# A change to a kernel

A Trainium2 kernel in raw Bass. Each change is traced through the code before it is run; then its result is given, and at the end why.

## The inputs

From the reference program:

~~~python
kernel_name = 'mk_recurrent_d1_jaxref_r4_39b83b'
_drawn_inputs = setup_inputs
def setup_inputs(seed: int=0):
    np.random.seed(seed)
    _w = jnp.asarray
    def _L0_attn_setup():
        import jax, jax.numpy as jnp
        import numpy as np
        import math
        DIM = 256
        HEADS = 16
        HEAD_DIM = DIM // HEADS
        B, N = (1, 1024)
        key = jax.random.key(seed)
        k1, k2, k3, k4 = jax.random.split(key, 4)
        content = jax.random.normal(k1, (B, N, DIM), dtype=jnp.float32)
        Wq = jnp.eye(DIM, dtype=jnp.float32) + 0.02 * jax.random.normal(k2, (DIM, DIM), dtype=jnp.float32)
        Wk = jnp.eye(DIM, dtype=jnp.float32) + 0.02 * jax.random.normal(k3, (DIM, DIM), dtype=jnp.float32)
        Wv = jnp.eye(DIM, dtype=jnp.float32) + 0.02 * jax.random.normal(k4, (DIM, DIM), dtype=jnp.float32)
        return {'content': content, 'Wq': Wq, 'Wk': Wk, 'Wv': Wv}
    _L0_attn_in = _L0_attn_setup()
    def _L0_ffn_setup():
        import jax, jax.numpy as jnp
        import numpy as np
        BLOCK = 16
        _GRID = jnp.array([0.0, 0.5, 1.0, 1.5, 2.0, 3.0, 4.0, 6.0], dtype=jnp.float32)
        _MID = jnp.array([0.25, 0.75, 1.25, 1.75, 2.5, 3.5, 5.0], dtype=jnp.float32)
        def fp4_quant_dequant(x):
            shape = x.shape
            xb = x.reshape(shape[:-1] + (shape[-1] // BLOCK, BLOCK))
            scale = jnp.max(jnp.abs(xb), axis=-1, keepdims=True) / 6.0
            scale = jnp.maximum(scale, jnp.float32(1e-12))
            xn = xb / scale
            idx = jnp.searchsorted(_MID, jnp.abs(xn))
            q = _GRID[idx] * jnp.sign(xn) * scale
            return q.reshape(shape)
        def fp4_linear(x, w):
            xq = fp4_quant_dequant(x)
            wq = fp4_quant_dequant(w)
            return jnp.einsum('bsk,nk->bsn', xq, wq)
        key = jax.random.key(seed)
        k1, k2, k3, k4 = jax.random.split(key, 4)
        H, I = (256, 704)
        x = jax.random.normal(k1, (4, 1024, H), dtype=jnp.float32)
        w_gate = jax.random.normal(k2, (I, H), dtype=jnp.float32) * 0.02
        w_up = jax.random.normal(k3, (I, H), dtype=jnp.float32) * 0.02
        w_down = jax.random.normal(k4, (H, I), dtype=jnp.float32) * 0.02
        return {'x': x, 'w_gate': w_gate, 'w_up': w_up, 'w_down': w_down}
    _L0_ffn_in = _L0_ffn_setup()
    _d = {'L0_attn_content': _L0_attn_in['content'], 'L0_attn_Wq': _L0_attn_in['Wq'], 'L0_attn_Wk': _L0_attn_in['Wk'], 'L0_attn_Wv': _L0_attn_in['Wv'], 'L0_ffn_w_gate': _L0_ffn_in['w_gate'], 'L0_ffn_w_up': _L0_ffn_in['w_up'], 'L0_ffn_w_down': _L0_ffn_in['w_down']}
    _x0 = _d['L0_attn_content']
    _d['L0_attn_content'] = jax.random.normal(jax.random.fold_in(jax.random.key(seed), 1), (4, 2048, 256), dtype=_x0.dtype)
    del _x0
    return _d
def setup_inputs(seed=0):
    import zlib
    import numpy as np
    out = dict(_drawn_inputs(seed))
    spreads = {}
    factors = {'L0_attn_Wq': 8.0,
     'L0_attn_Wk': 8.0,
     'L0_attn_Wv': 8.0,
     'L0_ffn_w_gate': 8.0,
     'L0_ffn_w_up': 8.0,
     'L0_ffn_w_down': 8.0}
    for name, (base, spread) in spreads.items():
        noise = np.random.default_rng([zlib.crc32(name.encode()), seed]).standard_normal(out[name].shape)
        drawn = base * np.exp(spread * noise) if base else spread * noise
        out[name] = jnp.asarray(drawn.astype(out[name].dtype))
    for name, factor in factors.items():
        out[name] = (out[name] * factor).astype(out[name].dtype)
    return out
~~~

## The kernel

This version passes the check below. Parts that the changes do not touch are left out, as marked.

~~~python
from contextlib import ExitStack
import concourse.bass as bass
from concourse import mybir
ALU = mybir.AluOpType
ACT = mybir.ActivationFunctionType
AX = mybir.AxisListType
F32 = mybir.dt.float32
BF16 = mybir.dt.bfloat16
I32 = mybir.dt.int32
P = 128
HEADS = 16
QB = 16
EPS = 1e-5
SCALE_FLOOR = 1e-12
EXPONENT = 0x7F800000
HALF_STEP = 1.5 * 2.0 ** 22
TIES_DOWN = 1.0 - 2.0 ** -22
class Shapes:
    def __init__(self, content, w_gate):
        self.B, self.N, self.D = content.shape
        self.FF = w_gate.shape[0]
        self.TOKENS = self.B * self.N
        self.TILES = self.TOKENS // P
        self.QT = self.N // P
        self.HD = self.D // HEADS
        self.DC = self.D // P
        self.FFC = -(-self.FF // P)
        self.FFR = self.FF - (self.FFC - 1) * P
        self.HALF = self.FF // 2
        self.BH = self.B * HEADS
def split_blocks(ap):
    return ap.rearrange("p (b e) -> p b e", e=QB)
def per_block(ap):
    return ap.unsqueeze(2).to_broadcast([ap.shape[0], ap.shape[1], QB])
def prepare(nc, s, t, dram):
    with ExitStack() as ctx:
        def sb(name, shape, dt):
            return ctx.enter_context(nc.sbuf_tensor(name, shape, dt))
        def sem(name):
            return ctx.enter_context(nc.semaphore(name))
        D, FF, FFC, FFR, DC = s.D, s.FF, s.FFC, s.FFR, s.DC
        GU = FFC * D
        WIDE = 2 * GU + DC * FF
# ... lines 44 to 51 left out
        turned = [ctx.enter_context(nc.psum_tensor(f"w_turned{i}", [P, 8 * P], F32)) for i in range(4)]
# ... lines 53 to 68 left out
        def _(sp):
            sp.wait_ge(pads_zeroed, 2)
            for src, dst in ((dram["w_gate"], gate_raw), (dram["w_up"], up_raw)):
                sp.dma_start(dst[:, 0:FFC - 1, :], src[0:(FFC - 1) * P, :].rearrange("(r p) k -> p r k", p=P)).then_inc(w_loaded, 16)
                sp.dma_start(dst[0:FFR, FFC - 1, :], src[(FFC - 1) * P:FF, :]).then_inc(w_loaded, 16)
            sp.dma_start(down_raw, dram["w_down"].rearrange("(r p) k -> p r k", p=P)).then_inc(w_loaded, 16)
            for b in range(s.B):
                sp.dma_start(t["xg"][:, b * s.QT * D:(b + 1) * s.QT * D].rearrange("p (i d) -> p i d", d=D),
                             dram["x"][b].rearrange("(i p) d -> p i d", p=P)).then_inc(x_loaded[b], 16)
            for w in range(3):
                sp.dma_start(t["w_qkv"][:, w], dram["w_qkv"][w].rearrange("(c p) n -> p c n", p=P)).then_inc(qkv_loaded, 16)
            sp.wait_ge(qkv_loaded, 48)
        @block.gpsimd
        def _(pool):
            pool.memset(gate_raw[:, FFC - 1, :], 0.0).then_inc(pads_zeroed, 1)
            pool.memset(up_raw[:, FFC - 1, :], 0.0).then_inc(pads_zeroed, 1)
            pool.memset(t["ident"][:], 0.0).then_inc(ident_step, 1)
            pool.memset(t["ident_bf"][:], 0.0).then_inc(ident_step, 1)
            pool.wait_ge(ident_step, 2)
            for m in (t["ident"], t["ident_bf"]):
                pool.affine_select(out=m[:], in_=m[:], compare_op=ALU.not_equal, fill=1.0, base=0,
                                   pattern=[[-1, P]], channel_multiplier=1).then_inc(ident_step, 1)
# ... lines 91 to 93 left out
            def chained(ins):
                nonlocal n
                n += 1
                ins.then_inc(dve_step, 1)
                dve.wait_ge(dve_step, n)
# ... lines 99 to 131 left out
        def turns():
            for w, src in enumerate((gate_raw, up_raw)):
                for c in range(DC):
                    yield ("in", w, c, src)
            for r in range(DC):
                yield ("out", r, None, down_raw)
# ... lines 138 to 152 left out
        def _(act):
            act.wait_ge(var_ready, 1)
            act.activation(tmp[:, 3], tmp[:, 2], ACT.Sqrt).then_inc(root_ready, 1)
            for n, (kind, a, c, src) in enumerate(turns()):
                act.wait_ge(w_turned, n + 1)
                if kind == "in":
                    act.activation(t["w_in"][:, c, a * FF:(a + 1) * FF], turned[n % 4][:, 0:FF], ACT.Copy).then_inc(w_copied, 1)
                else:
                    act.activation(t["w_out"][:, 0:FFC - 1, a * P:(a + 1) * P],
                                   turned[n % 4][:, 0:(FFC - 1) * P].rearrange("p (r n) -> p r n", n=P), ACT.Copy)
                    act.activation(t["w_out"][0:FFR, FFC - 1, a * P:(a + 1) * P],
                                   turned[n % 4][0:FFR, (FFC - 1) * P:FFC * P], ACT.Copy).then_inc(w_copied, 1)
def project(nc, s, t, dram):
    with ExitStack() as ctx:
        def sb(name, shape, dt):
            return ctx.enter_context(nc.sbuf_tensor(name, shape, dt))
        def sem(name):
            return ctx.enter_context(nc.semaphore(name))
        D, DC, HD = s.D, s.DC, s.HD
        TG = 4
        W = TG * P
        STEPS = s.TILES // TG
# ... lines 175 to 179 left out
        ps_x = ctx.enter_context(nc.psum_tensor("ps_x", [P, DC * W], F32))
        ps_qk = [ctx.enter_context(nc.psum_tensor(f"ps_qk{i}", [P, DC * W], F32)) for i in range(2)]
        ps_v = ctx.enter_context(nc.psum_tensor("ps_v", [P, TG * D], F32))
# ... lines 183 to 195 left out
        QSCALE = HD ** -0.5
# ... lines 197 to 268 left out
        def _(pool):
            pool.sem_inc(low_ready, 1)
            with pool.Fori(0, STEPS // 2) as i:
                for p in range(2):
                    g = 2 * i + p
                    for w in range(2):
                        pool.wait_ge(mid_ready, 2 * g + w + 1)
                        pool.tensor_tensor(parts[:, p, w, 2, :], rest[:, w, :], parts[:, p, w, 1, :],
                                           ALU.subtract).then_inc(low_ready, 1)
# ... lines 278 to 293 left out
def feed_forward(nc, s, t, dram):
    with ExitStack() as ctx:
        def sb(name, shape, dt):
            return ctx.enter_context(nc.sbuf_tensor(name, shape, dt))
        def sem(name):
            return ctx.enter_context(nc.semaphore(name))
        D, DC, FF, FFC, FFR, HALF = s.D, s.DC, s.FF, s.FFC, s.FFR, s.HALF
        T = s.TILES
        NX, NH = D // QB, FF // QB
# ... lines 303 to 315 left out
        ps_gate = ctx.enter_context(nc.psum_tensor("ps_gate", [P, 2, 512], F32))
        ps_up = ctx.enter_context(nc.psum_tensor("ps_up", [P, 2, 512], F32))
        ps_x = ctx.enter_context(nc.psum_tensor("ps_fx", [P, 512], F32))
        ps_h = ctx.enter_context(nc.psum_tensor("ps_fh", [P, 8 * P], F32))
        ps_o = ctx.enter_context(nc.psum_tensor("ps_fo", [P, 512], F32))
# ... lines 321 to 340 left out
        def _(dve):
# ... lines 342 to 354 left out
            def steps_of_x(i, p):
                dve.wait_ge(x_scaled, i + 3)
                dve.tensor_scalar(xmagic[:, p].bitcast(I32), xv[:, p].bitcast(I32), EXPONENT, None, ALU.bitwise_and).then_inc(x_magic, 1)
                dve.wait_ge(x_magic, 2 * i + 1)
                dve.tensor_scalar(xmagic[:, p], xmagic[:, p], 1.0, HALF_STEP, ALU.max, ALU.mult).then_inc(x_magic, 1)
            def hidden(i, p):
# ... lines 361 to 365 left out
                dve.wait_ge(h_chain, H0 + HC * i + 1)
                dve.tensor_reduce(hsc[:, p, 0], split_blocks(h[:, p]), AX.X, ALU.max, apply_absolute_value=True).then_inc(h_chain, 1)
                dve.wait_ge(h_chain, H0 + HC * i + 2)
                dve.tensor_scalar(hsc[:, p, 1], hsc[:, p, 0], 1.0 / 6.0, SCALE_FLOOR, ALU.mult, ALU.max).then_inc(h_chain, 1)
                dve.wait_ge(h_chain, H0 + HC * i + 3)
                dve.reciprocal(hsc[:, p, 2], hsc[:, p, 1]).then_inc(h_chain, 1)
                dve.wait_ge(h_chain, H0 + HC * i + 4)
                dve.tensor_scalar(hsc[:, p, 2], hsc[:, p, 2], TIES_DOWN, None, ALU.mult).then_inc(h_chain, 1)
            def steps_of_h(i, p):
                dve.wait_ge(h_scaled, i + 1)
                dve.tensor_scalar(hmagic[:, p].bitcast(I32), h[:, p].bitcast(I32), EXPONENT, None, ALU.bitwise_and).then_inc(h_magic, 1)
                dve.wait_ge(h_magic, 2 * i + 1)
                dve.tensor_scalar(hmagic[:, p], hmagic[:, p], 1.0, HALF_STEP, ALU.max, ALU.mult).then_inc(h_magic, 1)
            def result(i, p):
                dve.wait_ge(out_silu, i + 1)
                dve.tensor_scalar(t["xg"][:, bass.ds(i * D, D)], g_out[:, p], 1.0, None, ALU.mult).then_inc(g_step, 1)
            def step(i, p, x=True, h=True, o=True):
                if x:
                    normalise(i + 1, 1 - p)
                if h:
                    hidden(i, p)
                if x:
                    steps_of_x(i + 1, 1 - p)
                if o:
                    result(i - 1, 1 - p)
                if h:
                    steps_of_h(i, p)
# ... lines 393 to 401 left out
        def _(pool):
            def scale_x(i, p):
                pool.wait_ge(x_chain, XC * i + XC)
                pool.tensor_tensor(split_blocks(xv[:, p]), split_blocks(xn[:, p]), per_block(xsc[:, p, 2]), ALU.mult).then_inc(x_scaled, 1)
            def round_x(i, p):
                pool.wait_ge(x_magic, 2 * i + 2)
                pool.tensor_tensor(xv[:, p], xv[:, p], xmagic[:, p], ALU.add).then_inc(xq_step, 1)
                pool.wait_ge(xq_step, 3 * i + 7)
                pool.tensor_tensor(xv[:, p], xv[:, p], xmagic[:, p], ALU.subtract).then_inc(xq_step, 1)
                pool.wait_ge(xq_step, 3 * i + 8)
                pool.wait_ge(xq_turned, i + 1)
                pool.tensor_tensor(split_blocks(xq[:, p]), split_blocks(xv[:, p]), per_block(xsc[:, p, 1]), ALU.mult).then_inc(xq_step, 1)
            def scale_h(i, p):
                pool.wait_ge(h_chain, H0 + HC * i + HC)
                pool.tensor_tensor(split_blocks(h[:, p]), split_blocks(h[:, p]), per_block(hsc[:, p, 2]), ALU.mult).then_inc(h_scaled, 1)
            def round_h(i, p):
                pool.wait_ge(h_magic, 2 * i + 2)
                pool.tensor_tensor(h[:, p], h[:, p], hmagic[:, p], ALU.add).then_inc(hq_step, 1)
                pool.wait_ge(hq_step, 3 * i + 7)
                pool.tensor_tensor(h[:, p], h[:, p], hmagic[:, p], ALU.subtract).then_inc(hq_step, 1)
                pool.wait_ge(hq_step, 3 * i + 8)
                pool.wait_ge(hq_turned, i + 1)
                pool.tensor_tensor(split_blocks(hq[:, p]), split_blocks(h[:, p]), per_block(hsc[:, p, 1]), ALU.mult).then_inc(hq_step, 1)
            def step(i, p, x=True, h=True, o=True):
                if x:
                    scale_x(i + 1, 1 - p)
                if x:
                    round_x(i + 1, 1 - p)
                if h:
                    scale_h(i, p)
                if h:
                    round_h(i, p)
# ... lines 434 to 444 left out
        def _(pe):
            def turn_x(i, p):
                pe.wait_ge(xq_step, 3 * i + 9)
                pe.wait_ge(xqT_ready, i)
                for c in range(DC):
                    last = pe.transpose(ps_x[:, c * P:(c + 1) * P], xq[:, p, c * P:(c + 1) * P], t["ident"][:])
                last.then_inc(xq_turned, 1)
            def gate_up(i, p):
                pe.wait_ge(xqT_ready, i + 1)
                pe.wait_ge(h_chain, HC * i)
                for w, ps in enumerate((ps_gate, ps_up)):
                    for a in range(2):
                        for c in range(DC):
                            last = pe.matmul(ps[:, a, 0:HALF], xqT[:, p, c * P:(c + 1) * P],
                                             t["w_in"][:, c, (2 * w + a) * HALF:(2 * w + a + 1) * HALF],
                                             start=(c == 0), stop=(c == DC - 1))
                    last.then_inc(up_done, 1)
            def turn_h(i, p):
                pe.wait_ge(hq_step, 3 * i + 9)
                pe.wait_ge(hqT_ready, 2 * i)
                for c in range(FFC):
                    rows = P if c < FFC - 1 else FFR
                    last = pe.transpose(ps_h[0:rows, c * P:(c + 1) * P], hq[:, p, c * P:c * P + rows], t["ident"][:])
                last.then_inc(hq_turned, 1)
            def down(i, p):
                pe.wait_ge(hqT_ready, 2 * i + 2)
                pe.wait_ge(out_silu, i)
                for c in range(FFC):
                    rows = P if c < FFC - 1 else FFR
                    last = pe.matmul(ps_o[:, 0:D], hqT[0:rows, p, c, :], t["w_out"][0:rows, c, :],
                                     start=(c == 0), stop=(c == FFC - 1))
                last.then_inc(out_done, 1)
            def step(i, p, x=True, h=True, o=True):
                if x:
                    turn_x(i + 1, 1 - p)
                if o:
                    turn_h(i - 1, 1 - p)
                if o:
                    down(i - 1, 1 - p)
                if x:
                    gate_up(i + 1, 1 - p)
# ... lines 486 to 495 left out
        def _(act):
            def copy_x(i, p):
                act.wait_ge(xq_turned, i + 3)
                act.wait_ge(up_done, 2 * i)
                act.activation(xqT[:, p], ps_x[:, 0:D], ACT.Copy).then_inc(xqT_ready, 1)
            def gate(i, p):
                act.wait_ge(up_done, 2 * i + 1)
                act.wait_ge(h_chain, HC * i)
                act.activation(gated[:, p].rearrange("p (a n) -> p a n", a=2), ps_gate[:, :, 0:HALF], ACT.Silu).then_inc(gate_silu, 1)
            def copy_h(i, p):
                act.wait_ge(hq_turned, i + 3)
                act.wait_ge(out_done, i)
                act.activation(hqT[:, p, 0:FFC - 1, :], ps_h[:, 0:(FFC - 1) * P].rearrange("p (c n) -> p c n", n=P), ACT.Copy).then_inc(hqT_ready, 1)
                act.activation(hqT[0:FFR, p, FFC - 1, :], ps_h[0:FFR, (FFC - 1) * P:FFC * P], ACT.Copy).then_inc(hqT_ready, 1)
            def result(i, p):
                act.wait_ge(out_done, i + 1)
                act.wait_ge(g_step, i)
                act.activation(g_out[:, p], ps_o[:, 0:D], ACT.Silu).then_inc(out_silu, 1)
            def step(i, p, x=True, h=True, o=True):
                if o:
                    copy_h(i - 1, 1 - p)
                if x:
                    copy_x(i + 1, 1 - p)
                if o:
                    result(i - 1, 1 - p)
                if x:
                    gate(i + 1, 1 - p)
# ... lines 523 to 529 left out
def attention(nc, s, t, dram):
    with ExitStack() as ctx:
        def sb(name, shape, dt):
            return ctx.enter_context(nc.sbuf_tensor(name, shape, dt))
        def sem(name):
            return ctx.enter_context(nc.semaphore(name))
        N, QT, HD, BH, D = s.N, s.QT, s.HD, s.BH, s.D
        PR = 6 * HD
        BANK = 512
        BANKS = N // BANK
        CG = 4
        SLOTS = QT // CG
        BUFS = 3
        PROW = 4
        TB = 3
        qT = [sb(f"qT{n}", [PR + 3, N], BF16) for n in range(BUFS)]
        kT = [sb(f"kT{n}", [PR + 3, N], BF16) for n in range(BUFS)]
        v = sb("v", [P, BUFS, QT, 32], F32)
        negmax = sb("negmax", [P, BUFS, BANKS, QT], F32)
        negall = sb("negall", [P, BUFS, QT], F32)
        nrest = sb("nrest", [P, QT], F32)
        nparts = sb("nparts", [P, P // QT, QT], BF16)
        nrows = sb("nrows", [3 * QT, P], BF16)
        behind = sb("behind", [P, BUFS, BANKS, QT], F32)
        lower = sb("lower", [P, BANKS, QT], F32)
        bsum = sb("bsum", [P, 2, QT], F32)
        probs = sb("probs", [P, PROW, QT, P], F32)
        masked = sb("masked", [P, PROW, 2, P], F32)
        causal = sb("causal", [P, 2, P], F32)
        zeros = sb("zeros", [P, QT], F32)
        ones_17 = sb("ones_17", [P, 32], F32)
        o_sb = sb("o_sb", [P, BANK], F32)
        r_sb = sb("r_sb", [P, SLOTS, CG, 18], F32)
        den = sb("den", [P, SLOTS, CG], F32)
        den_behind = sb("den_behind", [P, BUFS, QT], F32)
        y = sb("y", [P, SLOTS, CG, HD], F32)
        ps_scan = ctx.enter_context(nc.psum_tensor("ps_scan", [P, BANKS * BANK], F32))
        ps_t = [ctx.enter_context(nc.psum_tensor(f"ps_t{n}", [P, BANK], F32)) for n in range(TB)]
        ps_o = ctx.enter_context(nc.psum_tensor("ps_o", [P, BANK], F32))
        order_of_tiles = [0, 1, 4, 15, 5, 14, 6, 13, 7, 12, 8, 11, 9, 10, 2, 3]
        units = []
        for q in order_of_tiles:
            free = (q + 1) * P // BANK
            b = 0
            while b < BANKS:
                n = 2 if b % 2 == 0 and b + 2 <= free else 1
                units.append((q, b, n))
                b += n
        U = len(units)
        def first_behind(u):
            q, b, n = units[u]
            return max((q + 1) * P, b * BANK)
        sums = [first_behind(u) < (units[u][1] + units[u][2]) * BANK for u in range(U)]
        NSUM = sum(sums)
        def owner(u):
            _, b, n = units[u]
            for back in range(u - 1, u - 1 - U, -1):
                _, b2, n2 = units[back % U]
                if b2 < b + n and b < b2 + n2:
                    return back % U, back < 0
        chunks = [(j, a, min(4, QT - a)) for j in range(QT) for a in range(j, QT, 4)]
        K = len(chunks)
        last_chunk = [max(k for k in range(K) if chunks[k][0] == j) for j in range(QT)]
        FROM, ROWS_AT = 10, 3
        order = []
        after = {}
        for j in range(QT):
            after.setdefault(last_chunk[j] + TB, []).append(("apply", j))
        after.setdefault(K + 4, []).append(("copy", 0))
        after.setdefault(K + 7, []).append(("turn", 0))
        after.setdefault(K + 9, []).append(("result", 0))
        after.setdefault(K + 12, []).append(("inverse", 0))
        after.setdefault(K + 15, []).append(("gate", 0))
        for u in range(U):
            order.append(("unit", u, 0))
            if u == ROWS_AT:
                order.append(("rows", 0, 1))
            for k in range(-K, K):
                if u <= FROM + k * U / K < u + 1:
                    now, back = (k, 1) if k >= 0 else (k + K, 2)
                    order += [(what, j, back) for what, j in after.get(now, [])]
                    if back == 1:
                        order += [(what, j, 2) for what, j in after.get(now + K, [])]
                    order.append(("chunk", now, back))
        assert sum(x[0] == "chunk" for x in order) == K and sum(x[0] == "apply" for x in order) == QT
        assert [x[0] for x in order].count("result") == 1
        full = [x for x in order if x[0] in ("rows", "chunk", "turn")]
        FRONT = [x for x in full if x[2] == 1]
        TAIL = [x for x in full if x[2] == 2]
        TK = len(full)
        assert TK % TB == 0 and full[-TB:] == FRONT[-TB:]
        def turn(step, what, k, back):
            known = isinstance(step, int)
            seq = FRONT if known and step == 1 else TAIL if known and step == BH + 1 else full
            at = seq.index((what, k, back))
            own = sum(x[0] != "turn" for x in seq[:at])
            if known and step == 1:
                return at, own, at % TB
            return (len(FRONT) + TK * (step - 2) + at, len(FRONT) + (TK - 1) * (step - 2) + own,
                    (len(FRONT) + at) % TB)
        def turn_before(step, what, k, back):
            known = isinstance(step, int)
            seq = FRONT if known and step == 1 else TAIL if known and step == BH + 1 else full
            at = seq.index((what, k, back)) - TB
            if at >= 0:
                other, at_step = seq[at], step
            elif known and step == 1:
                return None
            else:
                other, at_step = full[at], step - 1
                if known and step == 2:
                    other = FRONT[at]
            return other[0], turn(at_step, *other)[1]
        LOADS = 13
# ... lines 644 to 646 left out
        max_ready = sem("max_ready")
        sum_ready = sem("sum_ready")
        negall_ready = sem("negall_ready")
        split_step = sem("split_step")
# ... lines 651 to 654 left out
        lower_ready = sem("lower_ready")
# ... lines 656 to 661 left out
        NS, NB, NY = 5, 3, 5
        CONSTS = 7 + BUFS
        def start(eng, semaphore, value):
            eng.sem_inc(semaphore, value)
        def wait(eng, semaphore, value):
            if not isinstance(value, int) or value > 0:
                eng.wait_ge(semaphore, value)
        def exists(head):
            return not isinstance(head, int) or 0 <= head < BH
        LOOPS = (BH - 2) // BUFS
        def steps(eng, step):
            def known(i):
                step(i, i % BUFS, [(i - b) // BUFS + 1 for b in range(3)])
            known(0)
            known(1)
            with eng.Fori(0, LOOPS) as j:
                for n in range(BUFS):
                    step(BUFS * j + n + 2, (n + 2) % BUFS, [j + (n + 2 - b) // BUFS + 1 for b in range(3)])
            for i in range(BUFS * LOOPS + 2, BH + 2):
                known(i)
        block = ctx.enter_context(nc.Block())
        @block.sync
        def _(sp):
            def load(i, n):
                b, h = i // HEADS, i % HEADS
                cols, toks = bass.ds(h * HD, HD), bass.ds(b * N, N)
                for r, (q_part, k_part) in enumerate(((0, 0), (0, 1), (0, 2), (1, 0), (1, 1), (2, 0))):
                    for dst, w, part in ((qT[n], 0, q_part), (kT[n], 1, k_part)):
                        sp.dma_start(dst[r * HD:(r + 1) * HD, :], dram["qk"][w, part, cols, toks]).then_inc(loaded[n], 16)
                sp.dma_start(v[:, n], dram["v"][bass.ds(b, 1), bass.ds(h, 1), :, :]
                             .rearrange("a b p (t e) -> (a b p) t e", e=32)).then_inc(loaded[n], 16)
            def rows(i, n):
                sp.wait_ge(turn_read, turn(i + 1, "rows", 0, 1)[1] + 1)
                for part in range(3):
                    sp.dma_start(qT[n][PR + part:PR + part + 1, :].rearrange("o (t q) -> o t q", q=P),
                                 nrows[part * QT:(part + 1) * QT, :]).then_inc(rows_set[n], 16)
            def step(i, n, uses):
                if exists(i - 1):
                    rows(i - 1, (n - 1) % BUFS)
                if exists(i + 1):
                    wait(sp, applied, QT * (i - 1))
                    load(i + 1, (n + 1) % BUFS)
# ... lines 704 to 706 left out
        def _(pool):
            start(pool, behind_step, 1)
            start(pool, y_step, NY)
            pool.memset(behind[:], 0.0).then_inc(consts, 1)
            pool.memset(negmax[:], 1e30).then_inc(consts, 1)
            pool.memset(zeros[:], 0.0).then_inc(consts, 1)
            pool.memset(causal[:], 1.0).then_inc(consts, 1)
# ... lines 714 to 722 left out
            def split(i, n):
                at = NS * i
                neg = negall[:, n, :]
                pool.wait_ge(negall_ready, i + 1)
                wait(pool, lower_ready, i)
                pool.tensor_tensor(nparts[:, 0, :], neg, zeros[:], ALU.add).then_inc(split_step, 1)
                pool.wait_ge(split_step, at + 1)
                pool.tensor_tensor(nrest[:], neg, nparts[:, 0, :], ALU.subtract).then_inc(split_step, 1)
                pool.wait_ge(split_step, at + 2)
                pool.tensor_tensor(nparts[:, 1, :], nrest[:], zeros[:], ALU.add).then_inc(split_step, 1)
                pool.wait_ge(split_step, at + 3)
                pool.tensor_tensor(nparts[:, 2, :], nrest[:], nparts[:, 1, :], ALU.subtract).then_inc(split_step, 1)
                pool.wait_ge(behind_step, NB * i + 1)
                pool.tensor_tensor(lower[:], neg.unsqueeze(1).to_broadcast([P, BANKS, QT]), negmax[:, n], ALU.subtract).then_inc(split_step, 1)
            def mask(i, k, back):
                j, head = chunks[k][0], i - back
                pool.wait_ge(turn_read, turn(i, "chunk", k, back)[1] + 1)
                wait(pool, applied, QT * head + j - PROW + 1)
                for a in range(2):
                    pool.tensor_tensor(masked[:, j % PROW, a, :],
                                       probs[:, j % PROW, j, :], causal[:, a], ALU.mult).then_inc(mask_ready, 1)
            def sums_behind(i, n):
                pool.wait_ge(lower_ready, i + 1)
                at = 1 + NB * i
                pool.tensor_tensor(behind[:, n], lower[:], behind[:, n], ALU.mult).then_inc(behind_step, 1)
                pool.wait_ge(behind_step, at + 1)
                pool.tensor_tensor(bsum[:], behind[:, n, 0:2], behind[:, n, 2:4], ALU.add).then_inc(behind_step, 1)
                pool.wait_ge(behind_step, at + 2)
                pool.tensor_tensor(den_behind[:, n], bsum[:, 0], bsum[:, 1], ALU.add).then_inc(behind_step, 1)
            def result(i, n):
                at = NY * i + NY
                pool.wait_ge(result_read, i + 1)
                pool.tensor_tensor(den[:], r_sb[:, :, :, HD], den_behind[:, n].rearrange("p (s g) -> p s g", g=CG), ALU.add).then_inc(y_step, 1)
                pool.wait_ge(y_step, at + 1)
                pool.tensor_tensor(den[:, :, 1:CG], den[:, :, 1:CG], r_sb[:, :, 0:CG - 1, HD + 1], ALU.add).then_inc(y_step, 1)
                pool.wait_ge(y_step, at + 2)
                pool.tensor_tensor(den[:, :, 0], den[:, :, 0], r_sb[:, :, CG - 1, HD + 1], ALU.add).then_inc(y_step, 1)
            def gate(i):
                at = NY * i + NY
                pool.wait_ge(inverse_ready, i + 1)
                pool.tensor_tensor(y[:], r_sb[:, :, :, 0:HD], den[:].unsqueeze(3).to_broadcast([P, SLOTS, CG, HD]), ALU.mult).then_inc(y_step, 1)
                cols = t["xg"][:, bass.ds((i // HEADS) * (QT * D) + (i % HEADS) * HD, QT * D)] \
                    .rearrange("p (t d) -> p t d", d=D)[:, :, 0:HD]
                pool.wait_ge(y_step, at + 4)
                pool.tensor_tensor(cols, y[:].rearrange("p s g d -> p (s g) d"), cols, ALU.mult).then_inc(y_step, 1)
            def step(i, n, uses):
                for what, k, back in order:
                    if not exists(i - back):
                        continue
                    if what == "rows":
                        split(i - 1, (n - 1) % BUFS)
                        sums_behind(i - 1, (n - 1) % BUFS)
                    elif what == "chunk" and chunks[k][0] == chunks[k][1]:
                        mask(i, k, back)
                    elif what == "result":
                        result(i - 2, (n - 2) % BUFS)
                    elif what == "gate":
                        gate(i - 2)
            steps(pool, step)
        @block.vector
        def _(dve):
            def step(i, n, uses):
                for what, k, back in order:
                    if not exists(i - back):
                        continue
                    if what == "unit":
                        q, b, banks = units[k]
                        if k == 0:
                            wait(dve, behind_step, NB * (i - 2) + 1)
                        dve.wait_ge(scanned, U * i + k + 1)
                        dve.tensor_reduce(negmax[:, n, b, q:q + 1], ps_scan[:, b * BANK:(b + banks) * BANK], AX.X, ALU.max,
                                          negate=True).then_inc(max_ready, 1)
                    elif what == "result":
                        number, _, bank = turn(i, "turn", 0, 2)
                        dve.wait_ge(turned, number + 1)
                        dve.wait_ge(y_step, NY * (i - 2) + 4)
                        dve.tensor_copy(r_sb[:], ps_t[bank][:].rearrange("p (s g r) -> p s g r", s=SLOTS, g=CG)[:, :, :, 0:18]).then_inc(result_read, 1)
                    elif what == "inverse":
                        inverse(i - 2)
                if exists(i):
                    dve.wait_ge(max_ready, U * (i + 1))
                    dve.tensor_reduce(negall[:, n], negmax[:, n].rearrange("p b t -> p t b"), AX.X, ALU.min).then_inc(negall_ready, 1)
            def inverse(head):
                dve.wait_ge(y_step, NY * head + NY + 3)
                dve.reciprocal(den[:], den[:]).then_inc(inverse_ready, 1)
            for n in range(BUFS):
                dve.memset(kT[n][PR:PR + 3, :], 1.0).then_inc(consts, 1)
            dve.wait_ge(consts, CONSTS)
            steps(dve, step)
        @block.tensor
        def _(pe):
            pe.wait_ge(consts, CONSTS)
            def scan_unit(i, n, u):
                q, b, banks = units[u]
                o, of_head_before = owner(u)
                h = i - 1 if of_head_before else i
                if exists(h):
                    if sums[o]:
                        pe.wait_ge(sum_ready, NSUM * h + sum(sums[:o + 1]))
                    else:
                        pe.wait_ge(max_ready, U * h + o + 1)
                for a in range(b, b + banks):
                    last = pe.matmul(ps_scan[:, a * BANK:(a + 1) * BANK], qT[n][0:PR, q * P:(q + 1) * P],
                                     kT[n][0:PR, a * BANK:(a + 1) * BANK], start=True, stop=True)
                last.then_inc(scanned, 1)
            def take_bank(i, what, k, back):
                before = turn_before(i, what, k, back)
                if before and before[0] == "turn":
                    pe.wait_ge(result_read, i - 1)
                elif before:
                    pe.wait_ge(turn_read, before[1] + 1)
                return ps_t[turn(i, what, k, back)[2]]
            def maxima_rows(i):
                pe.wait_ge(split_step, NS * (i - 1) + 4)
                bank = take_bank(i, "rows", 0, 1)
                pe.transpose(bank[:].bitcast(BF16)[:, 0:P], nparts[:].rearrange("p k t -> p (k t)"),
                             t["ident_bf"][:]).then_inc(turned, 1)
            def chunk_scores(i, m, k, back):
                j, a, tiles = chunks[k]
                bank = take_bank(i, "chunk", k, back)
                pe.matmul(bank[:, 0:tiles * P], kT[m][:, j * P:(j + 1) * P],
                          qT[m][:, a * P:(a + tiles) * P], start=True, stop=True).then_inc(turned, 1)
            def apply_row(i, m, j, back):
                head, k = i - back, last_chunk[j]
# ... lines 847 to 864 left out
                pe.matmul(ps_o[32 * beside:32 * beside + 32, at], ones_17[:], masked[:, j % PROW, 1, :],
                          start=False, stop=True, skip_group_check=True).then_inc(applied, 1)
            def turn_result(i):
                pe.wait_ge(o_copied, i - 1)
                bank = take_bank(i, "turn", 0, 2)
                for a in range(SLOTS):
                    last = pe.transpose(bank[:, a * P:(a + 1) * P], o_sb[:, a * P:(a + 1) * P], t["ident"][:])
                last.then_inc(turned, 1)
            def step(i, n, uses):
                if exists(i):
# ... lines 875 to 889 left out
                    elif what == "turn":
                        turn_result(i)
            steps(pe, step)
        @block.scalar
        def _(act):
            act.wait_ge(consts, CONSTS)
            def sum_behind(i, n, u):
                q, b, banks = units[u]
                act.wait_ge(max_ready, U * i + u + 1)
                part = ps_scan[:, first_behind(u):(b + banks) * BANK]
                act.activation(part, part, ACT.Exp, bias=negmax[:, n, b, q:q + 1],
                               accum_out=behind[:, n, b, q:q + 1]).then_inc(sum_ready, 1)
            def copy_rows(i):
                number, _, bank = turn(i, "rows", 0, 1)
                act.wait_ge(turned, number + 1)
                act.activation(nrows[:], ps_t[bank][:].bitcast(BF16)[0:3 * QT, 0:P], ACT.Copy).then_inc(turn_read, 1)
                act.wait_ge(split_step, NS * i)
                act.activation(lower[:], lower[:], ACT.Exp).then_inc(lower_ready, 1)
            def exponentials(i, k, back):
                j, a, tiles = chunks[k]
                number, _, bank = turn(i, "chunk", k, back)
                act.wait_ge(turned, number + 1)
                if a == j:
                    wait(act, applied, QT * (i - back) + j - PROW + 1)
                act.activation(probs[:, j % PROW, a:a + tiles, :].rearrange("p t q -> p (t q)"),
                               ps_t[bank][:, 0:tiles * P], ACT.Exp).then_inc(turn_read, 1)
            def step(i, n, uses):
                if exists(i):
                    wait(act, behind_step, NB * (i - 2) + 1)
                for what, k, back in order:
                    if not exists(i - back):
                        continue
                    if what == "unit" and k >= LAG and sums[k - LAG]:
                        sum_behind(i, n, k - LAG)
                    elif what == "rows":
                        if exists(i - 2):
                            act.wait_ge(rows_set[(n - 2) % BUFS], 48 * uses[2])
                        copy_rows(i)
                    elif what == "chunk":
                        exponentials(i, k, back)
                    elif what == "copy":
                        act.wait_ge(applied, QT * (i - 1))
                        act.activation(o_sb[:], ps_o[:], ACT.Copy).then_inc(o_copied, 1)
                if exists(i):
                    for u in range(U - LAG, U):
                        if sums[u]:
                            sum_behind(i, n, u)
            LAG = 1
            steps(act, step)
def finish(nc, s, t, dram):
    with ExitStack() as ctx:
        W = s.QT * s.D
        x = ctx.enter_context(nc.sbuf_tensor("x_again", [P, 2, W], F32))
        x_loaded = [ctx.enter_context(nc.semaphore(f"x_again_loaded{p}")) for p in range(2)]
        added = ctx.enter_context(nc.semaphore("added"))
        out_stored = ctx.enter_context(nc.semaphore("out_stored"))
        block = ctx.enter_context(nc.Block())
        @block.sync
        def _(sp):
            for b in range(s.B):
                if b >= 2:
                    sp.wait_ge(added, b - 1)
                sp.dma_start(x[:, b % 2].rearrange("p (i d) -> p i d", d=s.D),
                             dram["x"][b].rearrange("(i p) d -> p i d", p=P)).then_inc(x_loaded[b % 2], 16)
        @block.vector
        def _(dve):
            for b in range(s.B):
                dve.wait_ge(x_loaded[b % 2], 16 * (b // 2 + 1))
                part = t["xg"][:, b * W:(b + 1) * W]
                dve.tensor_tensor(part, part, x[:, b % 2], ALU.add).then_inc(added, 1)
        @block.scalar
        def _(act):
            for b in range(s.B):
                act.wait_ge(added, b + 1)
                act.dma_start(dram["out"][b].rearrange("(i p) d -> p i d", p=P),
                              t["xg"][:, b * W:(b + 1) * W].rearrange("p (i d) -> p i d", d=s.D)).then_inc(out_stored, 16)
            act.wait_ge(out_stored, 16 * s.B)
def causal_attention_times_fp4_ffn(nc, x, wq, wk, wv, w_gate, w_up, w_down, out):
    s = Shapes(x, w_gate)
    dram = {
        "x": x, "w_qkv": (wq, wk, wv), "w_gate": w_gate, "w_up": w_up, "w_down": w_down, "out": out,
        "qk": nc.dram_tensor("qk_parts", [2, 3, s.D, s.TOKENS], BF16, kind="Internal").ap(),
        "v": nc.dram_tensor("v_rows", [s.B, HEADS, P, s.QT * 32], F32, kind="Internal").ap(),
    }
    with ExitStack() as ctx:
        def sb(name, shape, dt):
            return ctx.enter_context(nc.sbuf_tensor(name, shape, dt))
# ... lines 977 to 982 left out
        with ExitStack() as weights:
            for name, shape in (("w_qkv", [P, 3, s.DC, s.D]), ("w_in", [P, s.DC, 2 * s.FF]), ("w_out", [P, s.FFC, s.D])):
                t[name] = weights.enter_context(nc.sbuf_tensor(name, shape, F32))
# ... lines 986 to 990 left out
_INS = ["L0_attn_content", "L0_attn_Wq", "L0_attn_Wk", "L0_attn_Wv", "L0_ffn_w_gate", "L0_ffn_w_up", "L0_ffn_w_down"]
def kernel(**inputs):
# ... lines 993 to 998 left out
    for name in _INS:
        a = _np.ascontiguousarray(inputs[name])
        arrays[f"in_{name}_dram"] = a
        args.append(nc.dram_tensor(f"in_{name}_dram", a.shape, _mybir.dt.from_np(a.dtype), kind="ExternalInput").ap())
    shape = inputs["L0_attn_content"].shape
    args.append(nc.dram_tensor("out_0_dram", shape, _mybir.dt.float32, kind="ExternalOutput").ap())
# ... lines 1005 to 1008 left out
~~~

## The check

Each version is built for the chip and then run in the instruction-level simulator with its race detector on. The run must end, and the outputs must be finite and agree with the reference within bounds. A version can fail by a data race, a semaphore race, a deadlock, NaN or inf, wrong values, a read of memory that it has not written, or a refusal by the build. The simulator fills memory that was never written with NaN and refuses most reads of bytes that still belong to an earlier tile.

## Change 1, to the kernel above

~~~diff
--- before.py
+++ after.py
@@ -541,7 +541,8 @@
         SLOTS = QT // CG
         BUFS = 3
         PROW = 4
-        TB = 3
+        TB = 2
+        SB = 5
         qT = [sb(f"qT{n}", [PR + 3, N], BF16) for n in range(BUFS)]
         kT = [sb(f"kT{n}", [PR + 3, N], BF16) for n in range(BUFS)]
         v = sb("v", [P, BUFS, QT, 32], F32)
@@ -563,7 +564,7 @@
         den = sb("den", [P, SLOTS, CG], F32)
         den_behind = sb("den_behind", [P, BUFS, QT], F32)
         y = sb("y", [P, SLOTS, CG, HD], F32)
-        ps_scan = ctx.enter_context(nc.psum_tensor("ps_scan", [P, BANKS * BANK], F32))
+        ps_scan = ctx.enter_context(nc.psum_tensor("ps_scan", [P, SB * BANK], F32))
         ps_t = [ctx.enter_context(nc.psum_tensor(f"ps_t{n}", [P, BANK], F32)) for n in range(TB)]
         ps_o = ctx.enter_context(nc.psum_tensor("ps_o", [P, BANK], F32))
         order_of_tiles = [0, 1, 4, 15, 5, 14, 6, 13, 7, 12, 8, 11, 9, 10, 2, 3]
@@ -581,16 +582,26 @@
             return max((q + 1) * P, b * BANK)
         sums = [first_behind(u) < (units[u][1] + units[u][2]) * BANK for u in range(U)]
         NSUM = sum(sums)
-        def owner(u):
-            _, b, n = units[u]
-            for back in range(u - 1, u - 1 - U, -1):
-                _, b2, n2 = units[back % U]
-                if b2 < b + n and b < b2 + n2:
-                    return back % U, back < 0
+        place, at = [], 0
+        for _, _, n in units:
+            if at + n > SB:
+                at = 0
+            place.append(at)
+            at += n
+        def owners(u):
+            found = []
+            for bank in range(place[u], place[u] + units[u][2]):
+                back = next(x for x in range(u - 1, u - 1 - U, -1)
+                            if place[x % U] <= bank < place[x % U] + units[x % U][2])
+                if (back % U, back < 0) not in found:
+                    found.append((back % U, back < 0))
+            return found
+        def in_scan(u, columns=0):
+            return slice(place[u] * BANK + columns, (place[u] + units[u][2]) * BANK)
         chunks = [(j, a, min(4, QT - a)) for j in range(QT) for a in range(j, QT, 4)]
         K = len(chunks)
         last_chunk = [max(k for k in range(K) if chunks[k][0] == j) for j in range(QT)]
-        FROM, ROWS_AT = 10, 3
+        FROM, ROWS_AT = 11, 6
         order = []
         after = {}
         for j in range(QT):
@@ -604,6 +615,8 @@
             order.append(("unit", u, 0))
             if u == ROWS_AT:
                 order.append(("rows", 0, 1))
+            if u == ROWS_AT + 4:
+                order.append(("lower", 0, 1))
             for k in range(-K, K):
                 if u <= FROM + k * U / K < u + 1:
                     now, back = (k, 1) if k >= 0 else (k + K, 2)
@@ -771,6 +784,7 @@
                         continue
                     if what == "rows":
                         split(i - 1, (n - 1) % BUFS)
+                    elif what == "lower":
                         sums_behind(i - 1, (n - 1) % BUFS)
                     elif what == "chunk" and chunks[k][0] == chunks[k][1]:
                         mask(i, k, back)
@@ -790,7 +804,7 @@
                         if k == 0:
                             wait(dve, behind_step, NB * (i - 2) + 1)
                         dve.wait_ge(scanned, U * i + k + 1)
-                        dve.tensor_reduce(negmax[:, n, b, q:q + 1], ps_scan[:, b * BANK:(b + banks) * BANK], AX.X, ALU.max,
+                        dve.tensor_reduce(negmax[:, n, b, q:q + 1], ps_scan[:, in_scan(k)], AX.X, ALU.max,
                                           negate=True).then_inc(max_ready, 1)
                     elif what == "result":
                         number, _, bank = turn(i, "turn", 0, 2)
@@ -814,16 +828,17 @@
             pe.wait_ge(consts, CONSTS)
             def scan_unit(i, n, u):
                 q, b, banks = units[u]
-                o, of_head_before = owner(u)
-                h = i - 1 if of_head_before else i
-                if exists(h):
-                    if sums[o]:
-                        pe.wait_ge(sum_ready, NSUM * h + sum(sums[:o + 1]))
-                    else:
-                        pe.wait_ge(max_ready, U * h + o + 1)
-                for a in range(b, b + banks):
-                    last = pe.matmul(ps_scan[:, a * BANK:(a + 1) * BANK], qT[n][0:PR, q * P:(q + 1) * P],
-                                     kT[n][0:PR, a * BANK:(a + 1) * BANK], start=True, stop=True)
+                for o, of_head_before in owners(u):
+                    h = i - 1 if of_head_before else i
+                    if exists(h):
+                        if sums[o]:
+                            pe.wait_ge(sum_ready, NSUM * h + sum(sums[:o + 1]))
+                        else:
+                            pe.wait_ge(max_ready, U * h + o + 1)
+                for a in range(banks):
+                    at, keys = (place[u] + a) * BANK, (b + a) * BANK
+                    last = pe.matmul(ps_scan[:, at:at + BANK], qT[n][0:PR, q * P:(q + 1) * P],
+                                     kT[n][0:PR, keys:keys + BANK], start=True, stop=True)
                 last.then_inc(scanned, 1)
             def take_bank(i, what, k, back):
                 before = turn_before(i, what, k, back)
@@ -896,15 +911,13 @@
             def sum_behind(i, n, u):
                 q, b, banks = units[u]
                 act.wait_ge(max_ready, U * i + u + 1)
-                part = ps_scan[:, first_behind(u):(b + banks) * BANK]
+                part = ps_scan[:, in_scan(u, first_behind(u) - b * BANK)]
                 act.activation(part, part, ACT.Exp, bias=negmax[:, n, b, q:q + 1],
                                accum_out=behind[:, n, b, q:q + 1]).then_inc(sum_ready, 1)
             def copy_rows(i):
                 number, _, bank = turn(i, "rows", 0, 1)
                 act.wait_ge(turned, number + 1)
                 act.activation(nrows[:], ps_t[bank][:].bitcast(BF16)[0:3 * QT, 0:P], ACT.Copy).then_inc(turn_read, 1)
-                act.wait_ge(split_step, NS * i)
-                act.activation(lower[:], lower[:], ACT.Exp).then_inc(lower_ready, 1)
             def exponentials(i, k, back):
                 j, a, tiles = chunks[k]
                 number, _, bank = turn(i, "chunk", k, back)
@@ -925,6 +938,9 @@
                         if exists(i - 2):
                             act.wait_ge(rows_set[(n - 2) % BUFS], 48 * uses[2])
                         copy_rows(i)
+                    elif what == "lower":
+                        act.wait_ge(split_step, NS * i)
+                        act.activation(lower[:], lower[:], ACT.Exp).then_inc(lower_ready, 1)
                     elif what == "chunk":
                         exponentials(i, k, back)
                     elif what == "copy":
~~~

### Trace

1. The diff in order.
 - `TB = 2`, `SB = 5`: two `ps_t` banks, five scan banks.
 - `ps_scan` becomes `[P, SB * BANK]`.
 - `place`, `owners`, `in_scan` replace `owner`: units take banks in rotation.
 - `FROM, ROWS_AT = 11, 6`: moves chunks and "rows" in `order`.
 - A "lower" entry is added after unit 10. The Pool runs `sums_behind` there and ScalarE runs the Exp on `lower` there, instead of at "rows".
 - The DVE reduce and ScalarE sum address `ps_scan` through `in_scan`.
 - `scan_unit` waits on every owner (`max_ready`, `sum_ready`) and writes at `place[u]`.

2. Space. PSUM was 4 + 3 + 1 = 8 banks and is now 5 + 2 + 1 = 8. The Trainium skill's page on PSUM gives 8 banks of 2 KiB per partition, so it fits exactly. SBUF is unchanged.

3. Units. N = 2048, so BANKS = 4 and QT = 16. Tiles 0 to 6 give 4 units each (28), tiles 7 to 14 give 3 (24), and tile 15 gives 2: U = 54. In order: q0 is units 0-3, q1 4-7, q4 8-11, q15 12-13, q5 14-17, q14 18-20, q6 21-24, ending with q3 at 50-53.

4. Scan banks. Does any unit overwrite a bank that is still being read? Places: units 0-4 take banks 0-4, units 5-7 take 0-2, units 8-11 take 3, 4, 0, 1, unit 12 takes 2-3, and unit 13 takes 0-1 after the wrap. Its owners are units 10 and 11, and both are waited for. A middle unit, 28, takes 0-1 and is owned by 25. The last units 50-53 take 3, 4, 0, 1. Unit 0 of the next head takes bank 0, whose owner is `back = -2`, unit 52 of the head before, with `h = i - 1`. The range reaches `u - U`, so `next` always finds one. Each wait is for the last reader: `sum_ready` where a sum follows, `max_ready` otherwise. The rotation is sound.

5. Sum slice. `in_scan(u, first_behind(u) - b * BANK)` starts at `place[u] * BANK` plus the offset inside the unit and ends at the unit's last bank. For q = 0, b = 0 this is columns 128 to 512 of its bank, the same scores as before. It closes.

6. The "lower" move. `split(i - 1)` brings `split_step` to NS * i only after its fifth increment, and ScalarE waits for that before its Exp. `sums_behind` waits for `lower_ready`. The next `split` waits for `behind_step` at NB * i + 1, which its own earlier `sums_behind` meets. "lower" for a head comes at unit 10 of the following step, before the step in which `behind` of that buffer is reused. It closes.

7. Turn sequence. K = 16 + 12 + 8 + 4 = 40 and U / K = 1.35. With FROM = 11, chunks -8 to -1 (32 to 39, back 2) fall at units 0, 1, 2, 4, 5, 6, 8, 9, and chunks 0 to 31 fall from unit 11 to unit 52. "rows" at unit 6 comes before chunk 37. `full` is: chunks 32-36 at positions 0-4, rows at 5, chunks 37-39 at 6-8, chunks 0-6 at 9-15, "turn" at 16 (key K + 7, before chunk 7), chunk 7 at 17, chunk 8 at 18, ending with chunk 31 at 41. TK = 42 is even, and the last two entries of `full` and `FRONT` are chunks 30 and 31. Both asserts hold.

8. Bank reuse after "turn". With TB = 2 the predecessor of chunk 8 (18) is position 16, "turn". `take_bank` therefore issues `pe.wait_ge(result_read, i - 1)` before chunk 8. Formerly, with TB = 3, the entry that waited was chunk 9. Can the DVE deliver that result in time?

9. Positions. Chunk 7: 11 + 9.45 = 20.45, unit 20. Chunk 8: 11 + 10.8 = 21.8, unit 21. Chunk 9: 11 + 12.15 = 23.15, unit 23. "result" has key K + 9, so it stands just before chunk 9, after the entries of units 22 and 23. The DVE walks `order` in program order: reduce 21, reduce 22, reduce 23, then "result" with its `then_inc(result_read, 1)`. Each reduce first does `dve.wait_ge(scanned, U * i + k + 1)`.

10. First trip, i = 2, the first step with a "turn". TensorE reaches chunk 8 after scanning unit 21: `scanned` = 108 + 22 = 130. It waits for `result_read` >= 1, which is 0. The DVE waits at unit 22 for `scanned` >= 131. That scan is behind TensorE's blocked wait, and `result_read` has no other increment printed. This is a cycle.

11. Does the partly omitted TensorE `step` scan ahead? Breaking the cycle needs scan 23 issued before chunk 8 at unit 21, a lead of two units. The passing version bounds such a lead. There unit 13 (banks 2-3) waits for the sum of unit 11, which ScalarE does at its unit 12 entry, after the chunk at unit 11 (10 + 1.35 = 11.35). A lead of two would put scan 13 ahead of that chunk and block there. A uniform lead is thus at most one unit, which reaches scan 22 only; the DVE would then stop at reduce 23. The unseen lines themselves are not printed, and the diff does not alter them.

12. Old schedule as a contrast. With FROM = 10 chunk 9 was at 22.15, unit 22, and "result" stood directly before it, needing scans only through 22, which TensorE had issued already. The shorter rotation alone moves the wait ahead of units 22 and 23.

13. Weighing. The scan rotation, slices, "lower" move and PSUM space close. The two-bank rotation makes TensorE wait at chunk 8 for a DVE read that lies behind scans TensorE has not issued. It occurs on every schedule in step 2, before any output is stored. The forecast is a deadlock; the only reserve is the left-out part of TensorE's `step`.

Verdict before the run: it deadlocks (chance of passing: 5 in 100).

### Result

The version deadlocked.

~~~text
DeadlockException: Deadlock detected!
simulate(): machine quiescent with 8 timeline(s) still parked — deadlock:
  Core 0: PE waits for DVE, DVE waits for PE.
  The program has branches, so an instruction said to be still to come may never run.
  Core 0: PE is stuck at I-4569 (Matmult, kernel.py:858): result_read (Sem155) is 0 and must be >= 1. DVE I-3040 (TensorCopy, kernel.py:813) would add 1, but comes 5 instructions after I-3025, where DVE is stuck; 6 more instructions would add to it.
  Core 0: DVE is stuck at I-3025 (TensorReduce, kernel.py:807): scanned (Sem148) is 130 and must be >= 131. PE I-4302 (Matmult, kernel.py:840) adds 1 on each pass of its loop, and PE is stuck in that loop at I-4569; 269 more instructions would add to it.
  Core 0: SP is stuck at I-1557 (DMACopy, kernel.py:709): turn_read (Sem154) is 50 and must be >= 80. ACT I-7204 (Activation, kernel.py:927) adds 1 on each pass of its loop, and ACT is stuck in that loop at I-7373; 253 more instructions would add to it.
  Core 0: PL is stuck at I-1903 (RegisterAlu, just before kernel.py:755): turn_read (Sem154) is 50 and must be >= 51. ACT I-7204 (Activation, kernel.py:927) adds 1 on each pass of its loop, and ACT is stuck in that loop at I-7373; 253 more instructions would add to it.
  Core 0: ACT is stuck at I-7373 (RegisterAlu, just before kernel.py:927): turned (Sem153) is 51 and must be >= 52. PE I-4310 (Matmult, kernel.py:858) adds 1 on each pass of its loop, 
~~~

## Trying a fix

Step 10 found it: TensorE at chunk 8 needs `result_read` >= 1 (it is 0), while DVE at unit 22 needs `scanned` >= 131 (it is 130). The repair tried here puts "result" before unit 22; key `K + 8` does, keeping the bank wait.

~~~diff
--- before.py
+++ after.py
@@ -609,5 +609,5 @@
         after.setdefault(K + 4, []).append(("copy", 0))
         after.setdefault(K + 7, []).append(("turn", 0))
-        after.setdefault(K + 9, []).append(("result", 0))
+        after.setdefault(K + 8, []).append(("result", 0))
         after.setdefault(K + 12, []).append(("inverse", 0))
         after.setdefault(K + 15, []).append(("gate", 0))
~~~

"result" now stands at unit 21, just before chunk 8 and after "turn". DVE needs only `scanned` 130, which TensorE has reached, and `turned` from "turn". The Pool's `result` moves earlier too, but needs only that copy; "inverse" and "gate" stay behind it. `y_step` still guards `r_sb`. Counts and PSUM are unchanged. The reserve is a second fault in omitted TensorE lines or in steps the first deadlock hid. Chance of passing: 88 in 100.

The patched version passed the check.

The run confirms that key `K + 8` lets the check end with correct outputs; the patched version was not run on a chip. The patch cures the cycle: the DVE copy comes before the reductions of units 22 and 23, and the bank wait stays. It gives up neither the two-bank rotation nor the five scan banks. The key is still a literal. It puts the copy before chunk 8, which is early enough for this wait at `TB = 2` or more; only a depth of one would need it moved again.

## Why change 1 failed

The rule comes from the code: the entry `TB` places after "turn" waits for the DVE copy, so "result" must stand in `order` before that entry, or after it with no "unit" entry between them. Units between an earlier "result" and that entry do no harm. Before the change, `TB = 3` made that entry chunk 9, and key `K + 9` put the copy directly before it. A chip would be harmed (not run): the Trainium skill's page on debugging hangs lists unsatisfiable semaphore waits as a cause.

The trace in hindsight. The trace's forecast of a deadlock was right, by the true cause. Steps 8 to 10 decided it.

Step 12 has one false claim: "The shorter rotation alone moves the wait ahead of units 22 and 23". With `TB = 2` alone and `FROM = 10`, chunk 8 lies at 20.8 (unit 20) and "result" at 22.15 (unit 22), so the units between are 21 and 22. The shift to 11 gives 22 and 23; by the code, the cycle needs only the shorter rotation (not run).

Step 11 rested on TensorE's left-out `step`. The message's `scanned` at 130 settles the doubt: no scan beyond unit 21 had completed when TensorE stuck at chunk 8. The patched version leaves those lines alone and passes.

To carry over. When the depth of a rotating set of PSUM banks is shortened, find the entry that now waits for each special reader's release, and check in that reader's program order that nothing before the release needs work queued behind the wait.
